# A change to a kernel

A Trainium2 kernel in Tile. Each change is traced through the code before it is run; then its result is given, and at the end why.

## The inputs

From the reference program:

~~~python
kernel_name = 'mk_adj_resnorm_d2_adj_512_70ba11'
def setup_inputs(seed: int = 0):
    np.random.seed(seed)
    _w = jnp.asarray
    def _rec_inputs():
        import jax
        import jax.numpy as jnp
        _gk = jax.random.key(seed)
        x = -0.0005207 + 1.001 * jax.random.normal(jax.random.fold_in(_gk, 1), (64, 256, 512), jnp.float32)
        _a = jax.random.bernoulli(jax.random.fold_in(_gk, 2), 0.0625, (64, 256, 256))
        _a = jnp.logical_or(_a, jnp.eye(256, dtype=bool))
        _af = _a.astype(jnp.float32)
        adj = _af
        _nm = jnp.ones((64, 256), dtype=bool)
        nodemask = _nm
        return x, adj, nodemask
    x, adj, nodemask = _rec_inputs()
    def _L0_gnn_setup():
        import jax, jax.numpy as jnp
        import numpy as np
        N = 4096
        F_IN = 512
        UNITS = 64
        HEADS = 8
        NEG_BIG = -10000000000.0
        key = jax.random.key(seed)
        ks = jax.random.split(key, 7)
        X = jax.random.normal(ks[0], (1, N, F_IN), dtype=jnp.float32)
        A = (jax.random.uniform(ks[1], (1, N, N)) < 0.008).astype(jnp.float32)
        A = jnp.maximum(A, jnp.eye(N, dtype=jnp.float32)[None])
        glorot = lambda k, shp: jax.random.uniform(k, shp, jnp.float32, -1.0, 1.0) * jnp.sqrt(6.0 / (shp[-2] + shp[-1]))
        W = glorot(ks[2], (HEADS, F_IN, UNITS))
        b = jnp.zeros((HEADS, UNITS), dtype=jnp.float32)
        a_self = glorot(ks[3], (HEADS, UNITS, 1))[..., 0]
        a_neigh = glorot(ks[4], (HEADS, UNITS, 1))[..., 0]
        return {'X': X, 'A': A, 'W': W, 'b': b, 'a_self': a_self, 'a_neigh': a_neigh}
    _L0_gnn_all = _L0_gnn_setup()
    _L0_gnn_in = {k: v for k, v in _L0_gnn_all.items() if k in ('W', 'b', 'a_self', 'a_neigh', )}
    del _L0_gnn_all
    def _L1_gnn_setup():
        import jax, jax.numpy as jnp
        import numpy as np
        HEADS = 8
        DIM_HEAD = 64
        LA = 0.33
        LD = 0.33
        LG = 0.33
        key = jax.random.key(seed)
        ks = jax.random.split(key, 6)
        B, N, D = (4, 1024, 512)
        inner = HEADS * DIM_HEAD
        x = jax.random.normal(ks[0], (B, N, D), jnp.float32)
        mask = jax.random.uniform(ks[1], (B, N)) < 0.9
        adjacency_mat = (jax.random.uniform(ks[2], (B, N, N)) < 0.05).astype(jnp.float32)
        distance_mat = jax.random.uniform(ks[3], (B, N, N), jnp.float32) * 5.0
        W_qkv = jax.random.normal(ks[4], (D, inner * 3), jnp.float32) * 0.02
        W_out = jax.random.normal(ks[5], (inner, D), jnp.float32) * 0.02
        b_out = jnp.zeros((D,), jnp.float32)
        return {'x': x, 'mask': mask, 'adjacency_mat': adjacency_mat, 'distance_mat': distance_mat, 'W_qkv': W_qkv, 'W_out': W_out, 'b_out': b_out}
    _L1_gnn_all = _L1_gnn_setup()
    _L1_gnn_in = {k: v for k, v in _L1_gnn_all.items() if k in ('W_qkv', 'W_out', 'b_out', )}
    del _L1_gnn_all
    return {
        "x": x,
        "adj": adj,
        "nodemask": nodemask,
        "L0_gnn_W": _L0_gnn_in["W"],
        "L0_gnn_b": _L0_gnn_in["b"],
        "L0_gnn_a_self": _L0_gnn_in["a_self"],
        "L0_gnn_a_neigh": _L0_gnn_in["a_neigh"],
        "L1_gnn_W_qkv": _L1_gnn_in["W_qkv"],
        "L1_gnn_W_out": _L1_gnn_in["W_out"],
        "L1_gnn_b_out": _L1_gnn_in["b_out"],
    }
~~~

## The kernel

This version passes the check below. Parts that the changes do not touch are left out, as marked.

~~~python
from contextlib import ExitStack
import concourse.bass as bass
import concourse.tile as tile
from concourse import mybir
from concourse.masks import make_identity
from concourse._compat import with_exitstack
FT = mybir.dt.float32
BF = mybir.dt.bfloat16
U8 = mybir.dt.uint8
AF = mybir.ActivationFunctionType
ALU = mybir.AluOpType
AX = mybir.AxisListType
@with_exitstack
def kernel_body(
    ctx: ExitStack,
    tc: tile.TileContext,
    x: bass.AP,
    adj: bass.AP,
    nodemask: bass.AP,
    w0: bass.AP,
    b0: bass.AP,
    a_self: bass.AP,
# ... lines 23 to 27 left out
):
    nc = tc.nc
    P = 128
    NB, N, F = x.shape
    H, _, U = w0.shape
    T = N // P
    C = F // P
    HG = H // 2
    UA = U + 1
    UX = U + 2
    NEG = 1e10
    HIDE = 2.0**100
    TINY = 1e-30
    LA = 0.33
    L_BOTH = 0.33
    EPS = 1e-5
    consts = ctx.enter_context(tc.tile_pool(name="consts", bufs=1))
    io = ctx.enter_context(tc.tile_pool(name="io", bufs=3))
    work = ctx.enter_context(tc.tile_pool(name="work", bufs=2))
    small = ctx.enter_context(tc.tile_pool(name="small", bufs=4))
    dram = ctx.enter_context(
        tc.tile_pool(name="dram", bufs=3, space=bass.MemoryType.DRAM)
    )
    psum = ctx.enter_context(
        tc.tile_pool(name="psum", bufs=2, space=bass.MemoryType.PSUM)
    )
    def ps_tile(shape, name):
        return psum.tile(shape, FT, tag="mm", name=name, bufs=4)
    matmul = nc.tensor.matmul
    def transpose(dst, src):
        nc.tensor.transpose(dst, src, ident[: src.shape[0], : src.shape[0]])
    traced, last = set(), {}
    def in_order():
        new = []
        for ins in reversed(nc.cur_bb.bb.instructions):
            if ins.name in traced:
                break
            traced.add(ins.name)
            new.append(ins)
        for ins in reversed(new):
            if ins.engine in last:
                tc.add_manual_dep(
                    ins,
                    last[ins.engine],
                    mybir.DependencyInfo(
                        mybir.DependencyClass.NoSync, mybir.DependencyReason.DATA
                    ),
                    reason="order of the source",
                )
            last[ins.engine] = ins.name
    X, XB, ADJB, MROW = {}, {}, {}, {}
    B = 32
    Q = P // B
    def load_blocks(dst, src):
        for q in range(Q):
            nc.sync.dma_start(
                dst[q * B : (q + 1) * B],
                src.rearrange("(k r) (c q s) -> q r c k s", r=B, q=Q, s=B)[q],
            )
    def transpose_blocks(dst, src):
        nc.vector.transpose(
            dst.rearrange("p c n -> p (c n)"), src.rearrange("p c k s -> p (c k s)")
        )
    def load(b):
        XB[b] = io.tile([P, C, N // B, B], FT, tag="xb", name=f"xb_{b}", bufs=1)
        load_blocks(XB[b], x[b])
    def load_adj(b):
        ADJB[b] = io.tile([P, T, N // B, B], FT, tag="adj", name=f"adj_{b}", bufs=1)
        load_blocks(ADJB[b], adj[b])
        MROW[b] = io.tile([P, N], U8, tag="mask", name=f"mask_{b}", bufs=4)
        nc.sync.dma_start(MROW[b], nodemask[b].partition_broadcast(P))
    def load_rows(b):
        X[b] = io.tile([P, T, F], FT, tag="x", name=f"x_{b}", bufs=1)
        nc.sync.dma_start(X[b], x[b].rearrange("(t p) f -> p t f", p=P))
    mask_sb = io.tile([NB, N], U8, tag="mask", name="mask_sb", bufs=4)
    nc.sync.dma_start(mask_sb, nodemask)
    C2, F2 = C // 2, F // 2
    wf_sb = consts.tile([P, 7, C2, HG, UX], FT, name="wf_sb")
    wf12 = work.tile([P, C2, HG, UX], FT, tag="p", name="wf12", bufs=4)
    wf = [[wf_sb[:, 0], wf12], [wf_sb[:, 1], wf_sb[:, 2]]]
    a_bc = io.tile([P, 2, H, U], FT, tag="x1", name="a_bc", bufs=3)
    for k, a in enumerate((a_self, a_neigh)):
        nc.sync.dma_start(
            a_bc[:, k].rearrange("p h u -> p (h u)"),
            a.rearrange("h u -> (h u)").partition_broadcast(P),
        )
    for c in range(C):
        for g in range(2):
            nc.sync.dma_start(
                wf[c // C2][g][:, c % C2, :, :U],
                w0[g * HG : (g + 1) * HG, c * P : (c + 1) * P, :].rearrange("h p u -> p h u"),
            )
        if c == 1:
            load_rows(0)
    b0_bc = consts.tile([P, H, UX], FT, name="b0_bc")
# ... lines 123 to 127 left out
    wqk_sb = consts.tile([P, 7, C2, F], FT, name="wqk_sb")
    wv_sb = consts.tile([P, 7, C2, F2], FT, name="wv_sb")
    bo_bc = consts.tile([P, F], FT, name="bo_bc")
    wo_sb = consts.tile([P, C, F], FT, name="wo_sb")
    ident = consts.tile([P, P], FT, name="ident")
    make_identity(nc, ident)
    eps = consts.tile([P, 1], FT, name="eps")
    nc.vector.memset(eps, EPS)
    neg = consts.tile([P, 1], FT, name="neg")
    nc.vector.memset(neg, -NEG)
    ones = consts.tile([P, P // 4], FT, name="ones")
    nc.vector.memset(ones, 1.0 / LA)
    mhalf = consts.tile([P, T], FT, name="mhalf")
    nc.vector.memset(mhalf, -0.5)
    maskf = work.tile([NB, N], FT, tag="adjT", name="maskf", bufs=1)
# ... lines 143 to 146 left out
    hide = consts.tile([P, T, NB], FT, name="hide")
    nc.vector.tensor_scalar(hide, pm, -1.0, HIDE, op0=ALU.add, op1=ALU.mult)
    m33 = consts.tile([P, T, NB], FT, name="m33")
    nc.vector.tensor_scalar_mul(m33, pm, L_BOTH)
    maskz = work.tile([NB, N], FT, tag="far", name="maskz", bufs=1)
    nc.vector.transpose(maskz, maskf)
    rowmask = consts.tile([P, NB // B, N // B, B], FT, name="rowmask")
# ... lines 154 to 159 left out
    for c in range(C):
        for g in range(2):
            w = wf[c // C2][g][:, c % C2]
            prod = work.tile([P, 2, HG, U], FT, tag="pT", name=f"wa_{c}_{g}", bufs=4)
            nc.vector.tensor_mul(
                prod,
                w[:, :, :U].unsqueeze(1).to_broadcast([P, 2, HG, U]),
                a_bc[:, :, g * HG : (g + 1) * HG, :],
            )
            nc.vector.tensor_reduce(
                w[:, :, U:].rearrange("p h s -> p s h"), prod, AX.X, ALU.add
            )
    def right_factors(w, w12):
        w11, w21, w22, m1, m2, m3, m4 = (w[:, i] for i in range(7))
        nc.vector.tensor_add(m3, w22, w12)
        nc.vector.tensor_sub(m2, m3, w11)
        nc.vector.tensor_sub(m1, w11, w12)
        nc.vector.tensor_sub(m4, w21, m2)
    def load_weights1():
        wk1 = work.tile([P, C2, F], FT, tag="p", name="wk1", bufs=4)
        wv12 = work.tile([P, C2, F2], FT, tag="both", name="wv12", bufs=4)
        parts = w_qkv.rearrange("(k c p) (h s u) -> s k c p h u", k=2, p=P, s=3, u=U)
        def get(dst, s, k, heads=slice(0, H)):
            for c in range(C2):
                nc.sync.dma_start(
                    dst[:, c].rearrange("p (h u) -> p h u", u=U), parts[s, k, c][:, heads]
                )
        get(wqk_sb[:, 0], 0, 0)
        get(wqk_sb[:, 1], 0, 1)
        get(wk1, 1, 0)
        get(wqk_sb[:, 6], 1, 1)
        get(wv_sb[:, 0], 2, 0, slice(0, HG))
        get(wv12, 2, 0, slice(HG, H))
        get(wv_sb[:, 1], 2, 1, slice(0, HG))
        get(wv_sb[:, 2], 2, 1, slice(HG, H))
        nc.sync.dma_start(bo_bc, b_out.partition_broadcast(P))
        nc.sync.dma_start(wo_sb, w_out.rearrange("(c p) f -> p c f", p=P))
        def combine():
            q1, q2, s1, s2, s3, s4, k2 = (wqk_sb[:, i] for i in range(7))
            nc.vector.tensor_add(s1, wk1, k2)
            nc.vector.tensor_sub(s2, s1, q1)
            nc.vector.tensor_sub(s3, q1, wk1)
            nc.vector.tensor_sub(s4, q2, s2)
            right_factors(wv_sb, wv12)
        return combine
    k1, k2 = slice(0, C2), slice(C2, C)
    n1, n2 = slice(0, P), slice(P, N)
    def left_factors(sums, hT):
        t1, t2, t3, t4 = (sums[:, i] for i in range(4))
        nc.vector.tensor_sub(t1, hT[:, k1, n2], hT[:, k1, n1])
        nc.vector.tensor_sub(t2, hT[:, k2, n2], t1)
        nc.vector.tensor_sub(t3, hT[:, k2, n2], hT[:, k1, n2])
        nc.vector.tensor_sub(t4, hT[:, k2, n1], t2)
    BANK = dict(p1="chain", p6="chain", p7="chain", p4="chain", p2="alone", p5="pair", p3="pair")
    FIRST = ("p1", "p2", "p5")
    COPIES = dict(p1=11, p6=12, p7=22, p4=21)
    ADDED = {11: "alone", 22: "pair", 12: "pair"}
    def seven(name, shape, matmuls, out):
        banks = {}
        def product(p):
            if p in FIRST:
                banks[BANK[p]] = ps_tile(shape, f"{name}_{p}")
# ... lines 222 to 232 left out
            if p in COPIES:
                nc.scalar.copy(out[COPIES[p]], dst)
        def add(i):
            nc.vector.tensor_add(out[i], banks[ADDED[i]], out[i])
        return product, add
    def seven_rows(name, hT, sums, w, shape, out):
        left = dict(
            p1=hT[:, k1, n1],
            p2=hT[:, k2, n1],
            p6=sums[:, 1],
            p5=sums[:, 2],
            p7=sums[:, 0],
            p3=sums[:, 3],
            p4=hT[:, k2, n2],
        )
        right = dict(p1=0, p2=1, p6=4, p5=3, p7=5, p3=2, p4=6)
        return seven(
            name,
            shape,
            lambda p, d: [(d, left[p][:, c], w[:, right[p], c]) for c in range(C2)],
            out,
        )
    class LayerNorm:
        def __init__(self, src, b, what):
            self.src = src
            self.sums, self.nmean, self.rstd, self.shift = (
                small.tile([P, T], FT, tag=name, name=f"{name}_{what}_{b}")
                for name in ("sums", "nmean", "rstd", "shift")
            )
        def mean(self):
            nc.gpsimd.tensor_scalar_mul(self.nmean, self.sums, -1.0 / F)
        def squares(self):
            for t in range(T):
                junk = small.tile([P, F], BF, tag="junk", name="junk", bufs=1)
                nc.scalar.activation(
                    junk,
                    self.src[:, t, :],
                    AF.Square,
                    bias=self.nmean[:, t : t + 1],
                    accum_out=self.rstd[:, t : t + 1],
                )
            nc.gpsimd.tensor_scalar(
                self.rstd, self.rstd, 1.0 / F, EPS, op0=ALU.mult, op1=ALU.add
            )
            nc.gpsimd.tensor_tensor(self.rstd, self.rstd, mhalf, op=ALU.pow)
            nc.gpsimd.tensor_mul(self.shift, self.nmean, self.rstd)
        def apply(self):
            for t in range(T):
                nc.scalar.activation(
                    self.src[:, t, :],
                    self.src[:, t, :],
                    AF.Identity,
                    bias=self.shift[:, t : t + 1],
                    scale=self.rstd[:, t : t + 1],
                )
    V0, GB, CCOL, AT, CT = {}, {}, {}, {}, {}
    def proj0(b):
        xT = work.tile([P, C, N], FT, tag="xT", name=f"xT_{b}")
        xC = work.tile([P, 4, C2, P], FT, tag="xC", name=f"xC_{b}", bufs=1)
        V0[b] = work.tile([P, T, H, UX], FT, tag="v0", name=f"v0_{b}", bufs=1)
        GB[b] = work.tile([P, H, N + 1], FT, tag="gb", name=f"gb_{b}", bufs=1)
        CCOL[b] = small.tile([P, T, H], FT, tag="ccol", name=f"ccol_{b}", bufs=2)
        pa = work.tile([P, T, N], FT, tag="adjT", name=f"adjT_{b}", bufs=1)
        FAR = {}
        def far():
            AT[b] = work.tile([P, T, N], FT, tag="at", name=f"at_{b}", bufs=1)
            FAR[0] = work.tile([P, T, N], FT, tag="far", name=f"far_{b}", bufs=1)
            nc.scalar.activation(FAR[0], pa, AF.Exp, scale=-1.0)
            nc.scalar.activation(AT[b], pa, AF.Exp, bias=neg, scale=NEG)
            mrow = small.tile([P, N], FT, tag="mf", name=f"mf_{b}", bufs=1)
            nc.scalar.copy(mrow, MROW[b])
            FAR[1] = mrow
        def shared():
            mrow = FAR[1]
            CT[b] = work.tile([P, T, N], FT, tag="ct", name=f"ct_{b}", bufs=3)
# ... lines 308 to 317 left out
            even = work.tile([P, N], FT, tag="far", name=f"even_{b}", bufs=1)
# ... lines 319 to 323 left out
            )
        def from_rows():
            for t in range(T):
                pt = ps_tile([P, C, P], f"pt_{b}_{t}")
                for c in range(C):
                    transpose(pt[:, c, :], X[b][:, t, c * P : (c + 1) * P])
                nc.scalar.copy(xT[:, :, t * P : (t + 1) * P], pt)
        def rows():
# ... lines 332 to 335 left out
            grow = small.tile([H, N + 1], FT, tag="grow", name=f"grow_{b}", bufs=1)
            nb = small.tile([H, 1], FT, tag="nb", name=f"nb_{b}", bufs=2)
# ... lines 338 to 345 left out
            gs = dram.tile([H, N + 1], FT, tag="gs", name=f"gs_{b}")
            nc.sync.dma_start(gs, grow)
            nc.sync.dma_start(
                GB[b].rearrange("p h n -> p (h n)"),
                gs.rearrange("h n -> (h n)").partition_broadcast(P),
            )
        def columns():
            nd = small.tile([P, T, H], FT, tag="nd", name=f"nd_{b}", bufs=2)
            nc.vector.tensor_sub(
                nd,
                V0[b][:, :, :, U + 1],
                GB[b][:, :, N].unsqueeze(1).to_broadcast([P, T, H]),
            )
            nc.scalar.activation(CCOL[b], nd, AF.Exp, scale=0.8)
            nc.scalar.activation(V0[b][:, :, :, U], nd, AF.Exp, scale=0.2)
        def halves(t, g):
            return V0[b][:, t, g * HG : (g + 1) * HG]
        product, add = seven_rows(
            f"pf_{b}",
            xT,
            xC,
            wf_sb,
            [P, HG, UX],
            {10 * (t + 1) + g + 1: halves(t, g) for t in range(T) for g in range(2)},
        )
        def bias():
            nc.vector.tensor_add(
                V0[b], V0[b], b0_bc.unsqueeze(1).to_broadcast([P, T, H, UX])
            )
        def features(t):
            for g in range(2):
                pf = ps_tile([P, HG, UX], f"pf_{b}_{t}_{g}")
                for c in range(C):
                    matmul(
                        pf,
                        xT[:, c, t * P : (t + 1) * P],
                        wf[c // C2][g][:, c % C2],
                        start=(c == 0),
                        stop=(c == C - 1),
                    )
                nc.vector.tensor_add(halves(t, g), pf, b0_bc[:, g * HG : (g + 1) * HG])
        def scaled(h):
            for t in range(T):
                nc.scalar.activation(
                    V0[b][:, t, h, :U],
                    V0[b][:, t, h, :U],
                    AF.Copy,
                    scale=V0[b][:, t, h, U : U + 1],
                )
        def transposes():
            transpose_blocks(xT, XB[b])
            left_factors(xC, xT)
        return dict(
            xT=transposes,
            product=product,
            add=add,
            bias=bias,
# ... lines 403 to 411 left out
    X1, NORM = {}, {}
    def attend0(b):
        pT = {}
        def weights(h):
            pT[h] = work.tile([P, T, N], FT, tag="pT", name=f"pT_{b}_{h}", bufs=4)
            for j in range(T):
                nc.vector.scalar_tensor_tensor(
                    pT[h][:, j, :],
                    GB[b][:, h, :N],
                    CCOL[b][:, j, h : h + 1],
                    AT[b][:, j, :],
                    op0=ALU.max,
                    op1=ALU.mult,
                )
        AV = {}
        def product(g, t):
            if t == 0:
                AV[g] = psum.tile([P, T, F], FT, tag="sc", name=f"av0_{b}_{g}", bufs=2)
# ... lines 430 to 440 left out
        def norm0(g, t):
            if b not in X1:
                X1[b] = io.tile([P, T, F], FT, tag="x1", name=f"x1_{b}", bufs=3)
            av = AV[g][:, t, : HG * UA].rearrange("p (h u) -> p h u", u=UA)
            rec = small.tile([P, HG], FT, tag="rec", name=f"rec0_{b}_{g}_{t}")
            nc.vector.reciprocal(rec, av[:, :, U])
            s = slice(g * HG * U, (g + 1) * HG * U)
            nc.vector.tensor_mul(
                X1[b][:, t, s].rearrange("p (h u) -> p h u", u=U),
                av[:, :, :U],
                rec.unsqueeze(2).to_broadcast([P, HG, U]),
            )
        def end():
            ln = NORM["l0", b] = LayerNorm(X1[b], b, "l0")
            for t in range(T):
                nc.vector.scalar_tensor_tensor(
                    X1[b][:, t, :],
                    X1[b][:, t, :],
                    0.0,
                    X[b][:, t, :],
                    op0=ALU.max,
                    op1=ALU.add,
                    accum_out=ln.sums[:, t : t + 1],
                )
            ln.mean()
            X.pop(b)
        return dict(
# ... lines 468 to 471 left out
            squares=lambda: NORM["l0", b].squares(),
            norm=lambda: NORM.pop(("l0", b)).apply(),
        )
    QK, V1 = {}, {}
    def proj1(b):
        hT = work.tile([P, C, N], FT, tag="xT", name=f"hT_{b}")
        hC = work.tile([P, 4, C2, P], FT, tag="hC", name=f"hC_{b}", bufs=1)
        QK[b] = work.tile([P, HG, 2, N], FT, tag="qk", name=f"qk_{b}", bufs=1)
        V1[b] = work.tile([P, T, H, U], FT, tag="v1", name=f"v1_{b}")
        hb = io.tile([P, C, N // B, B], FT, tag="hb", name=f"hb_{b}", bufs=1)
        hs = dram.tile([N, F], FT, tag="hs", name=f"hs_{b}")
        right = dict(
            p1=hT[:, k1, n1],
            p2=hT[:, k2, n1],
            p6=hC[:, 1],
            p5=hC[:, 0],
            p7=hC[:, 2],
            p3=hT[:, k2, n2],
            p4=hC[:, 3],
        )
        left = dict(p1=0, p2=1, p6=3, p5=2, p7=4, p3=5, p4=6)
        qk, qk_add = seven(
            f"pq_{b}",
            [P, HG, P],
            lambda p, d: [
                (d[:, g, :], wqk_sb[:, left[p], c, g * P : (g + 1) * P], right[p][:, c])
                for g in range(HG)
                for c in range(C2)
            ],
            {
                10 * (s + 1) + t + 1: QK[b][:, :, s, t * P : (t + 1) * P]
                for s in range(2)
                for t in range(T)
            },
        )
        v, v_add = seven_rows(
            f"pv_{b}",
            hT,
            hC,
            wv_sb,
            [P, F2],
            {
                10 * (t + 1) + g + 1: V1[b][:, t, g * HG : (g + 1) * HG].rearrange(
                    "p h u -> p (h u)"
                )
                for t in range(T)
                for g in range(2)
            },
        )
        def rows_to_blocks():
            nc.sync.dma_start(hs.rearrange("(t p) f -> p t f", p=P), X1[b])
            load_blocks(hb, hs)
        def transposes():
            transpose_blocks(hT, hb)
            left_factors(hC, hT)
        return dict(
            blocks=rows_to_blocks,
            hT=transposes,
            qk=qk,
            qk_add=qk_add,
            values=v,
            v_add=v_add,
        )
    PROBS, REC = {}, {}
    def softmax1(b):
        PROBS[b] = [
            work.tile([P, 2, T, N], FT, tag="p", name=f"p_{b}_{g}", bufs=4)
            for g in range(HG)
        ]
        both = {}
        def scores(g):
            pz = psum.tile([P, 2, T, N], FT, tag="sc", name=f"pz_{b}_{g}", bufs=2)
# ... lines 544 to 562 left out
        def pairs(g):
            p = PROBS[b][g]
            both[g] = work.tile([P, 2, N], FT, tag="both", name=f"both_{b}_{g}", bufs=4)
            nc.vector.scalar_tensor_tensor(
                both[g], p[:, :, 0, :], TINY, p[:, :, 1, :], op0=ALU.add, op1=ALU.add
            )
        def sums(pd, g):
            for r in range(2):
                k = 2 * (g % 2) + r
                matmul(
                    pd[k * 32 : (k + 1) * 32, g // 2, :],
                    ones,
                    both[g][:, r, :],
                    start=True,
                    stop=True,
                    tile_position=(0, 32 * k),
                )
        PD = {}
        def row_sums():
            pd = ps_tile([P, 2, N], f"pd_{b}")
            for g in range(HG):
                sums(pd, g)
            PD[0] = pd
        def invert():
            K = 2 * N // B
            zd = work.tile([P, K, B], FT, tag="far", name=f"zd_{b}", bufs=1)
# ... lines 589 to 591 left out
            inv = small.tile([P, K], FT, tag="inv", name=f"inv_{b}", bufs=2)
# ... lines 593 to 599 left out
            rec = work.tile([P, 2, N], FT, tag="rec1", name=f"rec1_{b}", bufs=1)
# ... lines 601 to 603 left out
            REC[b] = work.tile([P, 4, 2, N], FT, tag="rb", name=f"rb_{b}", bufs=1)
            rs = dram.tile([4, 2, N], FT, tag="rs", name=f"rs_{b}")
# ... lines 606 to 611 left out
    def attend1(b):
        oT = work.tile([P, C, N], FT, tag="oT", name=f"oT_{b}", bufs=1)
        av = {}
        def weights(g):
            p, k = PROBS[b][g], 2 * (g % 2)
            nc.vector.tensor_mul(
                p,
                p,
                REC[b][:, k : k + 2, g // 2, :]
                .unsqueeze(2)
                .to_broadcast([P, 2, T, N]),
            )
            nc.vector.tensor_add(
                p, p, CT[b].unsqueeze(1).to_broadcast([P, 2, T, N])
            )
# ... lines 627 to 654 left out
        PO = {}
        def values_project(g):
# ... lines 657 to 667 left out
            if g == 0:
                PO[0] = psum.tile([P, T, F], FT, tag="sc", name=f"po_{b}", bufs=2)
            for t in range(T):
# ... lines 671 to 677 left out
                if g == C - 1:
                    sum_up(PO[0][:, t, :], t)
        def residual():
            nc.vector.tensor_add(
                X1[b], X1[b], bo_bc.unsqueeze(1).to_broadcast([P, T, F])
            )
        def project(t):
            po = ps_tile([P, F], f"po_{b}_{t}")
            for c in range(C):
                matmul(
                    po,
                    oT[:, c, t * P : (t + 1) * P],
                    wo_sb[:, c, :],
                    start=(c == 0),
                    stop=(c == C - 1),
                )
            sum_up(po, t)
        def store():
            NORM.pop(("l1", b)).apply()
            nc.sync.dma_start(out[b].rearrange("(t p) f -> p t f", p=P), X1[b])
# ... lines 698 to 707 left out
        proj0=proj0, attend0=attend0, proj1=proj1, softmax1=softmax1, attend1=attend1
    )
    S = {}
    def do(stage, b, step, *args):
        if 0 <= b < NB:
            if (stage, b) not in S:
                S[stage, b] = stages[stage](b)
            S[stage, b][step](*args)
            in_order()
    def start():
        do("proj0", 0, "xT_rows")
        for t in range(T):
            do("proj0", 0, "features", t)
        do("proj0", 0, "rows")
        do("proj0", 0, "aT")
        do("proj0", 0, "far")
        do("proj0", 0, "shared")
        do("proj0", 0, "columns")
        for h in range(H):
            do("proj0", 0, "scaled", h)
    def attention0_beside_projections1(b):
        do("attend1", b - 3, "squares")
        do("proj1", b - 1, "qk", "p1")
        do("proj1", b - 1, "qk", "p2")
        if b > 0:
            do("proj0", b, "columns")
        do("proj1", b - 1, "qk", "p6")
        for h in range(HG):
            if b > 0:
                do("proj0", b, "scaled", h)
            do("attend0", b, "weights", h)
        do("attend1", b - 3, "store")
        do("proj1", b - 1, "qk_add", 11)
        do("proj1", b - 1, "qk", "p5")
        do("proj1", b - 1, "qk", "p7")
        do("attend1", b - 2, "residual")
        do("proj1", b - 1, "qk_add", 22)
        do("attend0", b, "product", 0, 0)
        if b > 0:
            for h in range(HG, H):
                do("proj0", b, "scaled", h)
        do("proj1", b - 1, "qk", "p4")
# ... lines 750 to 755 left out
        do("proj1", b - 1, "qk", "p3")
        do("proj1", b - 1, "qk_add", 12)
        do("proj0", b + 1, "xT")
        if b + 2 < NB:
# ... lines 760 to 797 left out
    def attention1_beside_projections0(b):
        do("attend1", b - 2, "values", 0)
        do("attend1", b - 2, "values", 1)
        do("softmax1", b - 1, "scores", 0)
        do("proj0", b + 1, "shared")
        do("softmax1", b - 1, "both", 0)
        do("softmax1", b - 1, "scores", 1)
        do("softmax1", b - 1, "both", 1)
        do("proj0", b + 1, "bias")
        do("attend1", b - 2, "values", 2)
        do("attend1", b - 2, "values", 3)
        do("softmax1", b - 1, "scores", 2)
        do("softmax1", b - 1, "both", 2)
        do("softmax1", b - 1, "scores", 3)
        do("softmax1", b - 1, "both", 3)
        do("attend1", b - 2, "project", 0)
        do("proj0", b + 1, "rows")
        do("proj1", b, "hT")
        do("attend1", b - 2, "project", 1)
        do("softmax1", b - 1, "sums")
        do("softmax1", b - 1, "invert")
        ps_tile([P, F], f"turn_{b}")
    def end():
        b = NB - 1
        do("proj1", b, "qk", "p1")
        do("attend1", b - 2, "squares")
        do("attend1", b - 2, "store")
        do("proj1", b, "qk", "p2")
        do("proj1", b, "qk_add", 11)
        do("proj1", b, "qk", "p6")
        do("attend1", b - 1, "weights", 0)
        do("proj1", b, "qk", "p5")
        do("proj1", b, "qk", "p7")
        do("proj1", b, "qk_add", 22)
        do("attend1", b - 1, "weights", 1)
        do("proj1", b, "qk", "p4")
        do("proj1", b, "qk", "p3")
        do("proj1", b, "qk_add", 12)
        do("attend1", b - 1, "weights", 2)
        do("attend1", b - 1, "weights", 3)
        do("attend1", b - 1, "values", 0)
        do("attend1", b - 1, "values", 1)
        do("attend1", b - 1, "residual")
        do("attend1", b, "residual")
        do("softmax1", b, "scores", 0)
        do("softmax1", b, "both", 0)
        do("softmax1", b, "scores", 1)
        do("softmax1", b, "both", 1)
        do("attend1", b - 1, "values", 2)
        do("attend1", b - 1, "values", 3)
        do("softmax1", b, "scores", 2)
        do("softmax1", b, "both", 2)
        do("softmax1", b, "scores", 3)
        do("softmax1", b, "both", 3)
        for name in ("p1", "p2", "p6", "p5", "p7"):
            do("proj1", b, "values", name)
        do("proj1", b, "v_add", 11)
        do("proj1", b, "v_add", 22)
        do("proj1", b, "values", "p4")
        do("proj1", b, "values", "p3")
        do("proj1", b, "v_add", 12)
        do("softmax1", b, "sums")
        do("softmax1", b, "invert")
        do("attend1", b - 1, "project", 0)
        do("attend1", b - 1, "project", 1)
        do("attend1", b - 1, "squares")
        do("attend1", b - 1, "store")
        for g in range(HG):
            do("attend1", b, "weights", g)
            do("attend1", b, "values_project", g)
        do("attend1", b, "squares")
        do("attend1", b, "store")
    in_order()
    start()
    if NB > 1:
        load(1)
        load_adj(1)
    right_factors(wf_sb, wf12)
    combine_weights1 = load_weights1()
    in_order()
    for b in range(NB):
        attention0_beside_projections1(b)
        if b == 0:
            combine_weights1()
            in_order()
        attention1_beside_projections0(b)
    end()
_INS = [
# ... lines 886 to 896 left out
def kernel(**inputs):
# ... lines 898 to 904 left out
    for name in _INS:
# ... lines 906 to 909 left out
        args.append(
            nc.dram_tensor(
# ... lines 912 to 917 left out
    args.append(
        nc.dram_tensor(
# ... lines 920 to 927 left out
~~~

## The check

Each version is built for the chip and then run in the instruction-level simulator with its race detector on. The run must end, and the outputs must be finite and agree with the reference within bounds. A version can fail by a data race, a semaphore race, a deadlock, NaN or inf, wrong values, a read of memory that it has not written, or a refusal by the build. The simulator fills memory that was never written with NaN and refuses most reads of bytes that still belong to an earlier tile. Tile gives a tile its slot at its first write; tiles of one tag take their slots in the order in which the code first writes them, while other ready work may be reordered; a deadlock over slots is found when the kernel is built.

## Change 1, to the kernel above

~~~diff
--- before.py
+++ after.py
@@ -105,20 +105,23 @@
     wf_sb = consts.tile([P, 7, C2, HG, UX], FT, name="wf_sb")
     wf12 = work.tile([P, C2, HG, UX], FT, tag="p", name="wf12", bufs=4)
     wf = [[wf_sb[:, 0], wf12], [wf_sb[:, 1], wf_sb[:, 2]]]
-    a_bc = io.tile([P, 2, H, U], FT, tag="x1", name="a_bc", bufs=3)
-    for k, a in enumerate((a_self, a_neigh)):
-        nc.sync.dma_start(
-            a_bc[:, k].rearrange("p h u -> p (h u)"),
-            a.rearrange("h u -> (h u)").partition_broadcast(P),
-        )
-    for c in range(C):
-        for g in range(2):
-            nc.sync.dma_start(
+    for g in range(2):
+        for c in range(C):
+            nc.scalar.dma_start(
                 wf[c // C2][g][:, c % C2, :, :U],
                 w0[g * HG : (g + 1) * HG, c * P : (c + 1) * P, :].rearrange("h p u -> p h u"),
             )
-        if c == 1:
-            load_rows(0)
+    X[0] = io.tile([P, T, F], FT, tag="x", name="x_0", bufs=1)
+    for t in range(T):
+        nc.sync.dma_start(X[0][:, t, :], x[0, t * P : (t + 1) * P, :])
+    a2 = consts.tile([P, HG, 2, 2], FT, name="a2")
+    nc.vector.memset(a2, 0.0)
+    for k, a in enumerate((a_self, a_neigh)):
+        for r in range(2):
+            nc.sync.dma_start(
+                a2[r * U : (r + 1) * U, :, r, k],
+                a.rearrange("(g r) u -> r u g", r=2)[r],
+            )
     b0_bc = consts.tile([P, H, UX], FT, name="b0_bc")
     nc.vector.memset(b0_bc, 0.0)
     nc.sync.dma_start(
@@ -157,18 +160,6 @@
                 rowmask[k * B : (k + 1) * B, g].rearrange("p i b -> p (i b)"),
                 maskz[g * B : (g + 1) * B, :],
             )
-    for c in range(C):
-        for g in range(2):
-            w = wf[c // C2][g][:, c % C2]
-            prod = work.tile([P, 2, HG, U], FT, tag="pT", name=f"wa_{c}_{g}", bufs=4)
-            nc.vector.tensor_mul(
-                prod,
-                w[:, :, :U].unsqueeze(1).to_broadcast([P, 2, HG, U]),
-                a_bc[:, :, g * HG : (g + 1) * HG, :],
-            )
-            nc.vector.tensor_reduce(
-                w[:, :, U:].rearrange("p h s -> p s h"), prod, AX.X, ALU.add
-            )
     def right_factors(w, w12):
         w11, w21, w22, m1, m2, m3, m4 = (w[:, i] for i in range(7))
         nc.vector.tensor_add(m3, w22, w12)
@@ -192,15 +183,18 @@
         get(wv12, 2, 0, slice(HG, H))
         get(wv_sb[:, 1], 2, 1, slice(0, HG))
         get(wv_sb[:, 2], 2, 1, slice(HG, H))
-        nc.sync.dma_start(bo_bc, b_out.partition_broadcast(P))
-        nc.sync.dma_start(wo_sb, w_out.rearrange("(c p) f -> p c f", p=P))
-        def combine():
+        def combine(part):
             q1, q2, s1, s2, s3, s4, k2 = (wqk_sb[:, i] for i in range(7))
-            nc.vector.tensor_add(s1, wk1, k2)
-            nc.vector.tensor_sub(s2, s1, q1)
-            nc.vector.tensor_sub(s3, q1, wk1)
-            nc.vector.tensor_sub(s4, q2, s2)
-            right_factors(wv_sb, wv12)
+            if part == 0:
+                nc.vector.tensor_add(s1, wk1, k2)
+                nc.vector.tensor_sub(s2, s1, q1)
+            elif part == 1:
+                nc.vector.tensor_sub(s3, q1, wk1)
+            elif part == 2:
+                nc.vector.tensor_sub(s4, q2, s2)
+            else:
+                right_factors(wv_sb, wv12)
+            in_order()
         return combine
     k1, k2 = slice(0, C2), slice(C2, C)
     n1, n2 = slice(0, P), slice(P, N)
@@ -259,10 +253,10 @@
                 small.tile([P, T], FT, tag=name, name=f"{name}_{what}_{b}")
                 for name in ("sums", "nmean", "rstd", "shift")
             )
-        def mean(self):
-            nc.gpsimd.tensor_scalar_mul(self.nmean, self.sums, -1.0 / F)
-        def squares(self):
-            for t in range(T):
+        def mean(self, ts=slice(0, T)):
+            nc.gpsimd.tensor_scalar_mul(self.nmean[:, ts], self.sums[:, ts], -1.0 / F)
+        def squares(self, ts=slice(0, T)):
+            for t in range(ts.start, ts.stop):
                 junk = small.tile([P, F], BF, tag="junk", name="junk", bufs=1)
                 nc.scalar.activation(
                     junk,
@@ -271,13 +265,14 @@
                     bias=self.nmean[:, t : t + 1],
                     accum_out=self.rstd[:, t : t + 1],
                 )
+            rstd = self.rstd[:, ts]
             nc.gpsimd.tensor_scalar(
-                self.rstd, self.rstd, 1.0 / F, EPS, op0=ALU.mult, op1=ALU.add
-            )
-            nc.gpsimd.tensor_tensor(self.rstd, self.rstd, mhalf, op=ALU.pow)
-            nc.gpsimd.tensor_mul(self.shift, self.nmean, self.rstd)
-        def apply(self):
-            for t in range(T):
+                rstd, rstd, 1.0 / F, EPS, op0=ALU.mult, op1=ALU.add
+            )
+            nc.gpsimd.tensor_tensor(rstd, rstd, mhalf[:, ts], op=ALU.pow)
+            nc.gpsimd.tensor_mul(self.shift[:, ts], self.nmean[:, ts], rstd)
+        def apply(self, ts=slice(0, T)):
+            for t in range(ts.start, ts.stop):
                 nc.scalar.activation(
                     self.src[:, t, :],
                     self.src[:, t, :],
@@ -286,11 +281,43 @@
                     scale=self.rstd[:, t : t + 1],
                 )
     V0, GB, CCOL, AT, CT = {}, {}, {}, {}, {}
+    SEL = {}
+    def attention_vectors():
+        pwa = ps_tile([P, HG, C, 4], "pwa")
+        for g in range(HG):
+            pw = psum.tile([P, C, P], FT, tag="sc", name=f"pw_{g}", bufs=2)
+            for c in range(C):
+                for r in range(2):
+                    matmul(
+                        pw[r * U : (r + 1) * U, c, :],
+                        wf[c // C2][g // 2][:, c % C2, 2 * (g % 2) + r, :U],
+                        ident,
+                        start=True,
+                        stop=True,
+                    )
+            wT = work.tile([P, C, P], FT, tag="pT", name=f"wT_{g}", bufs=4)
+            nc.scalar.copy(wT, pw)
+            for c in range(C):
+                matmul(pwa[:, g, c, :], wT[:, c, :], a2[:, g], start=True, stop=True)
+            for k in range(2):
+                nc.vector.tensor_copy(
+                    wf[k][g // 2][:, :, 2 * (g % 2) : 2 * (g % 2) + 2, U:],
+                    pwa[:, g, k * C2 : (k + 1) * C2, :].rearrange("p c (r s) -> p c r s", r=2),
+                )
+    def selectors():
+        sel = SEL[0] = work.tile([H, H + 1, P], FT, tag="rb", name="sel", bufs=1)
+        nc.vector.memset(sel[:, H, :], 1.0)
+        nc.vector.tensor_copy(
+            sel[:, :H, :], ident[:H, :H].unsqueeze(2).to_broadcast([H, H, P])
+        )
     def proj0(b):
         xT = work.tile([P, C, N], FT, tag="xT", name=f"xT_{b}")
-        xC = work.tile([P, 4, C2, P], FT, tag="xC", name=f"xC_{b}", bufs=1)
+        if b > 1:
+            xC = work.tile([P, 4, C2, P], FT, tag="xC", name=f"xC_{b}", bufs=1)
         V0[b] = work.tile([P, T, H, UX], FT, tag="v0", name=f"v0_{b}", bufs=1)
-        GB[b] = work.tile([P, H, N + 1], FT, tag="gb", name=f"gb_{b}", bufs=1)
+        if b > 1:
+            gb = work.tile([P, H, N + 1], FT, tag="gb", name=f"gb_{b}", bufs=1)
+            GB[b] = [gb[:, h, :N] for h in range(H)]
         CCOL[b] = small.tile([P, T, H], FT, tag="ccol", name=f"ccol_{b}", bufs=2)
         pa = work.tile([P, T, N], FT, tag="adjT", name=f"adjT_{b}", bufs=1)
         FAR = {}
@@ -346,44 +373,85 @@
             gs = dram.tile([H, N + 1], FT, tag="gs", name=f"gs_{b}")
             nc.sync.dma_start(gs, grow)
             nc.sync.dma_start(
-                GB[b].rearrange("p h n -> p (h n)"),
+                gb.rearrange("p h n -> p (h n)"),
                 gs.rearrange("h n -> (h n)").partition_broadcast(P),
             )
+        ROW = {}
+        def maxima():
+            pr = psum.tile([P, T, F], FT, tag="sc", name=f"pr_{b}", bufs=2)
+            ps = pr[:H, 0, :].rearrange("h (s n) -> h s n", s=2)
+            for s in range(2):
+                for t in range(T):
+                    transpose(ps[:, s, t * P : (t + 1) * P], V0[b][:, t, :, U + s])
+            grow = small.tile([H, N + 1], FT, tag="grow", name=f"grow_{b}", bufs=1)
+            nb = small.tile([H, 1], FT, tag="nb", name=f"nb_{b}", bufs=2)
+            nc.vector.tensor_reduce(grow[:, N : N + 1], ps[:, 1, :], AX.X, ALU.max)
+            nc.vector.tensor_scalar_mul(nb, grow[:, N : N + 1], -0.8)
+            nc.scalar.activation(grow[:, :N], ps[:, 0, :], AF.Exp, bias=nb, scale=-0.8)
+            diag = small.tile([H, H], FT, tag="diag", name=f"diag_{b}", bufs=1)
+            nc.vector.tensor_scalar_mul(diag, ident[:H, :H], grow[:, N : N + 1])
+            matmul(pr[:, 1, :H], SEL[0][:, H, :], diag, start=True, stop=True)
+            ROW["max"] = pr[:, 1, :H]
+            ROW["rows"] = grow
+        def factors():
+            grow = ROW["rows"]
+            nc.vector.tensor_scalar(
+                grow[:, :N], grow[:, :N], 1.0, TINY, op0=ALU.min, op1=ALU.max
+            )
+            GB[b] = []
+            for g in range(2):
+                pg = psum.tile([P, HG, N], FT, tag="sc", name=f"pg_{b}_{g}", bufs=2)
+                for k in range(HG):
+                    matmul(
+                        pg[:, k, :],
+                        SEL[0][:, g * HG + k, :],
+                        grow[:, :N],
+                        start=True,
+                        stop=True,
+                    )
+                    GB[b].append(pg[:, k, :])
         def columns():
             nd = small.tile([P, T, H], FT, tag="nd", name=f"nd_{b}", bufs=2)
             nc.vector.tensor_sub(
                 nd,
                 V0[b][:, :, :, U + 1],
-                GB[b][:, :, N].unsqueeze(1).to_broadcast([P, T, H]),
+                (gb[:, :, N] if b > 1 else ROW["max"])
+                .unsqueeze(1)
+                .to_broadcast([P, T, H]),
             )
             nc.scalar.activation(CCOL[b], nd, AF.Exp, scale=0.8)
             nc.scalar.activation(V0[b][:, :, :, U], nd, AF.Exp, scale=0.2)
         def halves(t, g):
             return V0[b][:, t, g * HG : (g + 1) * HG]
-        product, add = seven_rows(
-            f"pf_{b}",
-            xT,
-            xC,
-            wf_sb,
-            [P, HG, UX],
-            {10 * (t + 1) + g + 1: halves(t, g) for t in range(T) for g in range(2)},
-        )
+        product, add = None, None
+        if b > 1:
+            product, add = seven_rows(
+                f"pf_{b}",
+                xT,
+                xC,
+                wf_sb,
+                [P, HG, UX],
+                {10 * (t + 1) + g + 1: halves(t, g) for t in range(T) for g in range(2)},
+            )
         def bias():
             nc.vector.tensor_add(
                 V0[b], V0[b], b0_bc.unsqueeze(1).to_broadcast([P, T, H, UX])
             )
-        def features(t):
-            for g in range(2):
-                pf = ps_tile([P, HG, UX], f"pf_{b}_{t}_{g}")
-                for c in range(C):
-                    matmul(
-                        pf,
-                        xT[:, c, t * P : (t + 1) * P],
-                        wf[c // C2][g][:, c % C2],
-                        start=(c == 0),
-                        stop=(c == C - 1),
-                    )
-                nc.vector.tensor_add(halves(t, g), pf, b0_bc[:, g * HG : (g + 1) * HG])
+        PF = {}
+        def features(t, g):
+            pf = PF[t, g] = ps_tile([P, HG, UX], f"pf_{b}_{t}_{g}")
+            for c in range(C):
+                matmul(
+                    pf,
+                    xT[:, c, t * P : (t + 1) * P],
+                    wf[c // C2][g][:, c % C2],
+                    start=(c == 0),
+                    stop=(c == C - 1),
+                )
+        def copied(t, g):
+            nc.vector.tensor_add(
+                halves(t, g), PF.pop((t, g)), b0_bc[:, g * HG : (g + 1) * HG]
+            )
         def scaled(h):
             for t in range(T):
                 nc.scalar.activation(
@@ -394,8 +462,12 @@
                 )
         def transposes():
             transpose_blocks(xT, XB[b])
-            left_factors(xC, xT)
+            if b > 1:
+                left_factors(xC, xT)
         return dict(
+            copied=copied,
+            maxima=maxima,
+            factors=factors,
             xT=transposes,
             product=product,
             add=add,
@@ -413,11 +485,12 @@
     def attend0(b):
         pT = {}
         def weights(h):
-            pT[h] = work.tile([P, T, N], FT, tag="pT", name=f"pT_{b}_{h}", bufs=4)
+            tag = "pT" if b > 0 or h < HG else "p" if h < HG + 2 else "both"
+            pT[h] = work.tile([P, T, N], FT, tag=tag, name=f"pT_{b}_{h}", bufs=4)
             for j in range(T):
                 nc.vector.scalar_tensor_tensor(
                     pT[h][:, j, :],
-                    GB[b][:, h, :N],
+                    GB[b][h],
                     CCOL[b][:, j, h : h + 1],
                     AT[b][:, j, :],
                     op0=ALU.max,
@@ -450,9 +523,11 @@
                 av[:, :, :U],
                 rec.unsqueeze(2).to_broadcast([P, HG, U]),
             )
-        def end():
-            ln = NORM["l0", b] = LayerNorm(X1[b], b, "l0")
-            for t in range(T):
+        def end(ts=slice(0, T)):
+            if ts.start == 0:
+                NORM["l0", b] = LayerNorm(X1[b], b, "l0")
+            ln = NORM["l0", b]
+            for t in range(ts.start, ts.stop):
                 nc.vector.scalar_tensor_tensor(
                     X1[b][:, t, :],
                     X1[b][:, t, :],
@@ -462,15 +537,16 @@
                     op1=ALU.add,
                     accum_out=ln.sums[:, t : t + 1],
                 )
-            ln.mean()
-            X.pop(b)
+            ln.mean(ts)
+            if ts.stop == T:
+                X.pop(b)
         return dict(
             weights=weights,
             product=product,
             norm0=norm0,
             end=end,
-            squares=lambda: NORM["l0", b].squares(),
-            norm=lambda: NORM.pop(("l0", b)).apply(),
+            squares=lambda *ts: NORM["l0", b].squares(*ts),
+            norm=lambda *ts: NORM["l0", b].apply(*ts),
         )
     QK, V1 = {}, {}
     def proj1(b):
@@ -478,8 +554,9 @@
         hC = work.tile([P, 4, C2, P], FT, tag="hC", name=f"hC_{b}", bufs=1)
         QK[b] = work.tile([P, HG, 2, N], FT, tag="qk", name=f"qk_{b}", bufs=1)
         V1[b] = work.tile([P, T, H, U], FT, tag="v1", name=f"v1_{b}")
-        hb = io.tile([P, C, N // B, B], FT, tag="hb", name=f"hb_{b}", bufs=1)
-        hs = dram.tile([N, F], FT, tag="hs", name=f"hs_{b}")
+        if b > 0:
+            hb = io.tile([P, C, N // B, B], FT, tag="hb", name=f"hb_{b}", bufs=1)
+            hs = dram.tile([N, F], FT, tag="hs", name=f"hs_{b}")
         right = dict(
             p1=hT[:, k1, n1],
             p2=hT[:, k2, n1],
@@ -524,7 +601,16 @@
         def transposes():
             transpose_blocks(hT, hb)
             left_factors(hC, hT)
+        PT = {}
+        def from_rows(t):
+            if t == 0:
+                PT[0] = psum.tile([P, T, C, P], FT, tag="sc", name=f"ph_{b}", bufs=2)
+            for c in range(C):
+                transpose(PT[0][:, t, c, :], X1[b][:, t, c * P : (c + 1) * P])
+            nc.scalar.copy(hT[:, :, t * P : (t + 1) * P], PT[0][:, t])
         return dict(
+            from_rows=from_rows,
+            hC=lambda: left_factors(hC, hT),
             blocks=rows_to_blocks,
             hT=transposes,
             qk=qk,
@@ -715,47 +801,121 @@
             S[stage, b][step](*args)
             in_order()
     def start():
+        tiles = [slice(t, t + 1) for t in range(T)]
+        selectors()
+        in_order()
         do("proj0", 0, "xT_rows")
-        for t in range(T):
-            do("proj0", 0, "features", t)
-        do("proj0", 0, "rows")
-        do("proj0", 0, "aT")
+        attention_vectors()
+        in_order()
+        for g in range(2):
+            for t in range(T):
+                do("proj0", 0, "features", t, g)
+                do("proj0", 0, "copied", t, g)
+            if g == 0:
+                do("proj0", 0, "aT")
+                load_adj(1)
         do("proj0", 0, "far")
+        do("proj0", 0, "maxima")
+        do("proj0", 0, "columns")
+        do("proj0", 0, "factors")
+        do("proj0", 1, "xT")
+        for h in range(HG):
+            do("proj0", 0, "scaled", h)
+            do("attend0", 0, "weights", h)
+        do("proj0", 1, "features", 0, 0)
+        do("proj0", 1, "features", 0, 1)
+        do("attend0", 0, "product", 0, 0)
+        do("attend0", 0, "product", 0, 1)
+        for h in range(HG, H):
+            do("proj0", 0, "scaled", h)
+            do("attend0", 0, "weights", h)
+        do("proj0", 1, "features", 1, 0)
+        do("attend0", 0, "product", 1, 0)
+        do("attend0", 0, "product", 1, 1)
+        do("proj0", 1, "features", 1, 1)
+        do("attend0", 0, "norm0", 0, 0)
+        do("attend0", 0, "norm0", 1, 0)
+        do("attend0", 0, "end", tiles[0])
+        do("attend0", 0, "squares", tiles[0])
+        do("attend0", 0, "norm0", 0, 1)
+        do("attend0", 0, "norm0", 1, 1)
+        do("attend0", 0, "end", tiles[1])
+        do("attend0", 0, "squares", tiles[1])
+        do("attend0", 0, "norm", tiles[0])
+        do("proj1", 0, "from_rows", 0)
+        do("attend0", 0, "norm", tiles[1])
+        for g in range(2):
+            do("proj0", 1, "copied", 0, g)
+        combine_weights1(0)
+        do("proj1", 0, "qk", "p1")
+        do("proj1", 0, "from_rows", 1)
+        do("proj1", 0, "hC")
+        do("proj1", 0, "qk", "p2")
+        do("proj1", 0, "qk", "p6")
+        do("proj1", 0, "qk_add", 11)
+        load_rows(1)
+        if NB > 2:
+            load(2)
+        for g in range(2):
+            do("proj0", 1, "copied", 1, g)
+        combine_weights1(1)
         do("proj0", 0, "shared")
-        do("proj0", 0, "columns")
-        for h in range(H):
-            do("proj0", 0, "scaled", h)
+        do("proj0", 1, "aT")
+        if NB > 2:
+            load_adj(2)
+        do("proj0", 1, "far")
+        do("proj1", 0, "qk", "p5")
+        do("proj1", 0, "qk", "p7")
+        do("proj0", 1, "maxima")
+        do("proj0", 1, "columns")
+        do("proj0", 1, "factors")
+        combine_weights1(2)
+        do("proj1", 0, "qk_add", 22)
     def attention0_beside_projections1(b):
-        do("attend1", b - 3, "squares")
-        do("proj1", b - 1, "qk", "p1")
-        do("proj1", b - 1, "qk", "p2")
-        if b > 0:
+        if b > 1:
+            do("attend1", b - 3, "squares")
+            do("proj1", b - 1, "qk", "p1")
+            do("proj1", b - 1, "qk", "p2")
             do("proj0", b, "columns")
-        do("proj1", b - 1, "qk", "p6")
+            do("proj1", b - 1, "qk", "p6")
         for h in range(HG):
-            if b > 0:
-                do("proj0", b, "scaled", h)
+            do("proj0", b, "scaled", h)
             do("attend0", b, "weights", h)
-        do("attend1", b - 3, "store")
-        do("proj1", b - 1, "qk_add", 11)
-        do("proj1", b - 1, "qk", "p5")
-        do("proj1", b - 1, "qk", "p7")
-        do("attend1", b - 2, "residual")
-        do("proj1", b - 1, "qk_add", 22)
+        if b > 1:
+            do("attend1", b - 3, "store")
+            do("proj1", b - 1, "qk_add", 11)
+            do("proj1", b - 1, "qk", "p5")
+            do("proj1", b - 1, "qk", "p7")
+            do("attend1", b - 2, "residual")
+            do("proj1", b - 1, "qk_add", 22)
+        else:
+            do("proj1", b - 1, "qk", "p4")
+            do("proj1", b - 1, "qk", "p3")
+            do("proj1", b - 1, "qk_add", 12)
         do("attend0", b, "product", 0, 0)
-        if b > 0:
-            for h in range(HG, H):
-                do("proj0", b, "scaled", h)
-        do("proj1", b - 1, "qk", "p4")
+        for h in range(HG, H):
+            do("proj0", b, "scaled", h)
+        if b > 1:
+            do("proj1", b - 1, "qk", "p4")
         do("attend0", b, "product", 0, 1)
         do("attend1", b - 2, "weights", 0)
         for h in range(HG, H):
             do("attend0", b, "weights", h)
         do("attend0", b, "norm0", 0, 0)
         do("attend0", b, "norm0", 0, 1)
-        do("proj1", b - 1, "qk", "p3")
-        do("proj1", b - 1, "qk_add", 12)
+        if b > 1:
+            do("proj1", b - 1, "qk", "p3")
+            do("proj1", b - 1, "qk_add", 12)
+        else:
+            do("proj0", 1, "shared")
+            combine_weights1(3)
+            right_factors(wf_sb, wf12)
+            in_order()
         do("proj0", b + 1, "xT")
+        if b == 1:
+            nc.sync.dma_start(bo_bc, b_out.partition_broadcast(P))
+            nc.sync.dma_start(wo_sb, w_out.rearrange("(c p) f -> p c f", p=P))
+            in_order()
         if b + 2 < NB:
             load(b + 2)
         do("proj1", b - 1, "values", "p1")
@@ -868,18 +1028,11 @@
         do("attend1", b, "squares")
         do("attend1", b, "store")
     in_order()
+    load(1)
+    combine_weights1 = load_weights1()
     start()
-    if NB > 1:
-        load(1)
-        load_adj(1)
-    right_factors(wf_sb, wf12)
-    combine_weights1 = load_weights1()
-    in_order()
-    for b in range(NB):
+    for b in range(1, NB):
         attention0_beside_projections1(b)
-        if b == 0:
-            combine_weights1()
-            in_order()
         attention1_beside_projections0(b)
     end()
 _INS = [
~~~

### Trace

1. Hunks in order.
 - Weight loads move to `nc.scalar.dma_start`. `X[0]` loads per row tile. `a_bc` (tag x1) goes; `a2` [128,4,2,2] is a new constant.
 - The Vector products that filled columns `U:` of wf go.
 - `combine` splits into four parts; the bo_bc and wo_sb loads move.
 - LayerNorm takes a slice `ts`.
 - New `attention_vectors` (mm, sc, pT), `selectors` (tag rb), `maxima` and `factors` (sc, grow, diag). `GB` becomes a list of APs, in PSUM for b=0,1. In `proj0`, `xC`, `gb` and the `seven_rows` call exist only for b>1.
 - `features` and `copied` split; `pT` tiles of b=0 heads 4–7 use tags p and both.
 - `end`, `squares` and `norm` take slices; proj1 gains `from_rows` and `hC`, and `hb`/`hs` exist only for b>0.
 - `start` does all of attend0(0), much of proj0(1) and proj1(0); the main loop begins at 1.

2. Who now writes wf columns `U:`? The DMA fills `:U`. `pw[r*U:(r+1)*U, c, :]` takes lhsT `wf[c // C2][g // 2][:, c % C2, 2 * (g % 2) + r, :U]` [128,64] against `ident`, which gives w transposed for head 2g+r. For g=3, r=1 that is head 7. `a2[r*U:(r+1)*U, :, r, k]` receives `"(g r) u -> r u g"`, so a2[(r,u),g,r,k]=a_k[2g+r,u], and the memset supplies zeros for r'≠r. Then `pwa[:, g, c, :]` has four columns (r,k), and the copy to `[P, C2, 2, 2]` places k at U+k. The right operand `a2[:, g]` is [128,2,2] against an output of [128,4]: four elements each, in the same order. All this precedes `features` in `start`, so columns U and U+1 are written first.

3. Can `start=True` on many regions of one bank destroy earlier results? The Trainium skill's PSUM page says first_mm clears written-bits over the bank and quadrants, not data. Every group here (`pw`, `pwa`, `pg`, the max row) is one matmul with start and stop, so no later accumulation depends on cleared bits. Outputs at partitions 0 and 64 match legal column tiles.

4. `maxima`, run for b=0. `pr[:H,0,:]` holds two rows of 256. The max of s=1 goes to grow[:,256]; `nb` = -0.8·max; grow[:, :256] = exp(-0.8·(f+max)). `diag` times the ones selector gives max_h on every partition in `pr[:,1,:H]`. `columns` subtracts it: V0 is in SBUF and the max in PSUM, so there is one PSUM input. The weight is max(exp(-0.8(f+max)), exp(0.8(n-max))); with the factor exp(0.2(n-max)) that `columns` writes to V0's column U and `scaled` applies, it is the leaky form up to a factor per row. The clamp to [TINY,1] in `factors` keeps that ratio, since CCOL is at most 1. `sel[k,h,p]` is 1 where k=h, so `pg[:,k,:]` is row h on all partitions. The selector's index H was memset to 1.

5. Is the PSUM operand legal in `weights`? `scalar_tensor_tensor` takes in0 `GB[b][h]` in PSUM, with AT and CCOL in SBUF. One PSUM tensor input on Vector is allowed.

6. Slots of tag sc (two, two banks each). First writes run pw_0..3, pr_0, pg_0_0, pg_0_1, av0_0_0, av0_0_1, ph_0, pr_1, pg_1_0, pg_1_1, av0_1_0.
 - pg_0_1 needs pr_0 free, after `columns`, which the source places before `factors`.
 - av0_0_0 needs pg_0_0 free, after weights 0–3, which come before product(0,0).
 - av0_0_1 needs pg_0_1 free, after weights 4–7, before product(1,0).
 - ph_0 needs av0_0_0 free: all four norm0 steps precede it.
 - pg_1_0 waits for `from_rows(1)`, which is earlier.
 - In attention0(1), weights 0–3 precede product(0,0).
 No consumer is placed after the allocation that needs it.

7. Tag mm (four slots): do the four held `pf_1_*` tiles block? Allocation needs the `pf_0_*` tiles, all read by `copied`. Next, pq p1 and p2 need two slots, and `copied(0,0)` and `copied(0,1)` come before p1. p6 reuses the chain. p5 comes after `copied(1,g)`. The Vector adds wait only for features issued earlier and for V0[0]'s slot, whose last reader product(1,1) is earlier too. No cycle.

8. Tag p: wf12, wk1, pT_0_4, pT_0_5 make four. Tag both: wv12, pT_0_6, pT_0_7 make three of four. Later `PROBS[0]` needs all four p slots. wk1 is last read in `combine(1)` and wf12 in `right_factors(wf_sb, wf12)` in attention0(1), while scores of 0 start in attention1(1). Tag pT holds wT_0..3, consumed before pT_0_0. Tag rb: `sel` is last read in factors(1), and REC[0] is written in attention1(1).

9. Combine order. p6 uses wqk index 3 (s2) after part 0; p5 uses index 2, part 0; p7 uses index 4 after part 1; p3 uses index 5 after part 2. Part 3 comes before `values`. `right_factors` for wf precedes the first product of proj0(2). bo_bc and wo_sb load in attention0(1), while residual(0) is in attention0(2).

10. proj1(0): p1 reads hT[:, k1, n1], filled by from_rows(0). `hC` follows from_rows(1), and p6, which reads hC[:,1], follows that. xT has two slots: hT_0 takes xT_0's after features(0), and xT_2 takes xT_1's.

11. `shared` now runs after `weights` for b=0 and 1. Does anything it needs get overwritten? For b=0 it precedes aT(1) and far(1), so adjT, far, mf and at are intact. For b=1 it precedes `proj0 2 xT`; the later aT and far of 2 lie in omitted lines. If the omitted lines of `shared` changed AT, the move would matter. The printed ones write CT and `even`, and AT comes from `far`, so the suspicion stays without a printed basis.

12. Do the input buffers turn over safely? xb_2 is loaded after xT(1); load_adj(1) and load_adj(2) each follow aT of the previous batch; load_rows(1) follows end(tiles[1]) of 0. Masks mask_sb, mask_0, 1, 2 fill four slots. In LayerNorm each slice writes its own column before reading it: end(t), mean(ts), squares(ts), norm(ts). `NORM["l0", 0]` is created at ts.start==0. The calls without arguments keep the full slice, so steady batches behave as before.

13. V0[1]: maxima(1) reads U and U+1 before `columns` overwrites U, and `scaled` comes in attention0(1). `bias` is called only for b+1≥2, and `copied` adds b0 for 0 and 1, so it is added once. Calls to `rows`, `blocks` and proj1 `hT` in the loop touch batches that have gb and hb.

14. The a2 loads have a stride in the last source dimension: one descriptor per element, 256 each, which the DMA page describes as slow yet working. Any allowance in the builder is not printed. Extra space is 64 bytes of a2 and a 32-byte diag, plus padding; a_bc never sized tag x1 beyond X1.

15. Weighing: no certain fault was found. The riskiest new access is GB held in PSUM across `start` into attention0(1), closed by weights 0–3 preceding product(0,0) and weights 4–7 preceding group 1. Residual doubt lies with the omitted part of `shared` and with builder checks on the a2 loads. The forecast is a pass.

Verdict before the run: it passes the check (chance of passing: 82 in 100).

### Result

The version passed the check. It also gave the right result on a Trainium2 chip.

## Why change 1 passed

A near version deadlocked:

~~~text
DeadlockException: Deadlock detected!
Tile pq_0_p1_461 (needed by I-462, InstMatmult from kernel.py::219) is waiting for a slot of tag 'mm' of pool 'psum' (bufs=4); all of that tag's slots are held by pf_1_0_0_342, pf_1_0_1_347, pf_1_1_0_389, pf_1_1_1_411.
Tile adj_2_519 (needed by I-520, InstDMACopy from kernel.py::83) is waiting for a slot of tag 'adj' of pool 'io' (bufs=1); all of that tag's slots are held by adj_1_264.
If the tiles on a line above must be live at the same time, raise bufs= for their tag or give some of them another tag.
  line 1072, in kernel: with _tile.TileContext(nc) as tc:
~~~

From that version to this one:

~~~diff
--- before.py
+++ after.py
@@ -289,7 +289,10 @@
             for c in range(C):
                 for r in range(2):
-                    transpose(
+                    matmul(
                         pw[r * U : (r + 1) * U, c, :],
                         wf[c // C2][g // 2][:, c % C2, 2 * (g % 2) + r, :U],
+                        ident,
+                        start=True,
+                        stop=True,
                     )
             wT = work.tile([P, C, P], FT, tag="pT", name=f"wT_{g}", bufs=4)
@@ -842,4 +845,6 @@
         do("proj1", 0, "from_rows", 0)
         do("attend0", 0, "norm", tiles[1])
+        for g in range(2):
+            do("proj0", 1, "copied", 0, g)
         combine_weights1(0)
         do("proj1", 0, "qk", "p1")
@@ -852,7 +857,6 @@
         if NB > 2:
             load(2)
-        for t in range(T):
-            for g in range(2):
-                do("proj0", 1, "copied", t, g)
+        for g in range(2):
+            do("proj0", 1, "copied", 1, g)
         combine_weights1(1)
         do("proj0", 0, "shared")
~~~

The place most easily broken is tag "mm" of pool `psum`, with `bufs=4`. In `start`, the four `features` calls for batch 1 take all four slots (`pf_1_0_0`, `pf_1_0_1`, `pf_1_1_0`, `pf_1_1_1`). Each is read only by its `copied` step, and `do("proj1", 0, "qk", "p1")` then needs a fifth tile.

What keeps it right is `for g in range(2): do("proj0", 1, "copied", 0, g)` ahead of `combine_weights1(0)` and p1. Two slots become free: p1 takes "chain", p2 takes "alone", and p6 goes into "chain" again. `copied(1, g)` then frees the other two before p5 opens "pair".

The near version put all four `copied` calls after p1, p2, p6 and `qk_add` 11. The other hunk, in `attention_vectors`, changes only how `pw` of tag "sc" is written and adds or frees no "mm" tile. Its message names `pq_0_p1_461` waiting while exactly those four `pf_1` tiles hold the tag. `in_order` ties each engine to source order, so the Vector adds that would free a slot could not pass the earlier `hC` and `qk_add` work: `hC` needs `from_rows(1)`, whose transposes stand behind p1 on the Tensor engine, and `qk_add` 11 needs p1 and p2. The `adj_2_519` line is likely a consequence: `adj_1_264` awaits a later step of the same stalled order.

The rule comes from the code and the message.

The trace in hindsight. Step 7 decided it: `copied(0,0)` and `copied(0,1)` come before p1, with p1 and p2 needing two slots and p6 reusing the chain. The near version's message confirms that count.

Step 11 rested on left-out lines of `shared`; the result settles that doubt for the checker and for the chip run. Step 14's doubt about the builder and the `a2` loads is settled too, since the version built and ran. Step 9's order for the first product of proj0(2) leans on left-out lines of attention0 (`values` p1 is printed after part 3), and step 12's turnover of the adjacency buffer on the left-out `aT`.

To carry over. When tiles that share a PSUM tag are held across newly interleaved work, count the live tiles against `bufs` at each new allocation, and check that the reader freeing a slot stands earlier in the source order that `in_order` enforces.
